# A change to a kernel

A Trainium2 kernel in Tile for eight cores. Each change is traced through the code before it is run; then its result is given, and at the end why.

## The inputs

From the reference program:

~~~python
kernel_name = 'mk_decoder_preln_d1_seqx_r8_fc4bb7'
~~~

The reference program's inputs, by name, type and shape, before any split over the cores:

~~~text
x: bfloat16 [32, 128, 128]
ctx_1024: bfloat16 [32, 77, 128]
L0_attn_Wq: bfloat16 [128, 128]
L0_attn_bq: bfloat16 [128]
L0_attn_Wk: bfloat16 [128, 128]
L0_attn_bk: bfloat16 [128]
L0_attn_Wv: bfloat16 [128, 128]
L0_attn_bv: bfloat16 [128]
L0_attn_Wo: bfloat16 [128, 128]
L0_attn_bo: bfloat16 [128]
L0_attn_m: bfloat16 [16]
L0_xattn_fm_w: bfloat16 [8, 8]
L0_xattn_fm_b: bfloat16 [8]
L0_xattn_fc_w: bfloat16 [128, 256]
L0_xattn_fc_b: bfloat16 [128]
L0_ffn_router_w: bfloat16 [16, 128]
L0_ffn_gate_up_proj: bfloat16 [16, 128, 256]
L0_ffn_down_proj: bfloat16 [16, 128, 128]
L0_ffn_shared_gate_w: bfloat16 [512, 128]
L0_ffn_shared_up_w: bfloat16 [512, 128]
L0_ffn_shared_down_w: bfloat16 [128, 512]
~~~

## The kernel

This version passes the check below. Parts that the changes do not touch are left out, as marked.

~~~python
from contextlib import ExitStack
from concourse import mybir
import concourse.bass as bass
AF = mybir.ActivationFunctionType
ALU = mybir.AluOpType
DT = mybir.dt
AX = mybir.AxisListType
F32, F16, BF16 = DT.float32, DT.float16, DT.bfloat16
B, T, D, H, K = 4, 128, 128, 16, 77
SHIFT_LN2 = 6
SH = SHIFT_LN2 * 0.6931471805599453
SSCALE = 2.0 ** (2 * SHIFT_LN2) / 128.0 ** 0.5
OFFSET = 70.0
def input_shard_spec():
    ax = ("core_a", "core_b", "hbm")
    return {"x": (ax, None, None), "ctx_1024": (ax, None, None)}
def fv(ap, dims, off=0):
    return bass.AP(ap.tensor, ap.offset + off, [ap.ap[0]] + [list(d) for d in dims])
def kernel(tc, ins, outs):
    nc = tc.nc
    ins = {k: v[:] for k, v in ins.items()}
    x, ctxi = ins["x"], ins["ctx_1024"]
    V, S, P, G = nc.vector, nc.scalar, nc.tensor, nc.gpsimd
    out = outs[0][:]
    with tc.sbuf_pool(name="cst", bufs=1) as cp, tc.sbuf_pool(name="wk", bufs=1) as wp, \
# ... lines 26 to 29 left out
        def ct(shape, dt, name):
            return cp.tile(shape, dt, name=name)
        sfx = [""]
        kept = {}
        def kt_(shape, dt, name):
            if name not in kept:
                kept[name] = ct(shape, dt, name)
            return kept[name]
        def wt(shape, dt, name, bufs=2):
            return wp.tile(shape, dt, name=name + sfx[0], bufs=1 if sfx[0] else bufs)
        def pa(shape=(128, 512), dt=F32):
            return ps.tile(list(shape), dt, name="pa", bufs=2, tag="pa")
        def pp():
            return px.tile([128, 2, 512], F32, name="pp", bufs=2, tag="pp")
        def gt(shape=(128, 512), dt=F32):
            return pf[0].tile(list(shape), dt, name="gt", bufs=2, tag="gt")
        def sb(shape=(128, 512), dt=F32):
            return pf[0].tile(list(shape), dt, name="sb", bufs=2, tag="sb")
        def switch_psum():
            early.close()
            pf.append(late.enter_context(tc.psum_pool(name="pf", bufs=1)))
        pm = pa
        xt = [ct([128, 2, D], BF16, f"xt{h}") for h in range(2)]
        wqkv = ct([128, 3 * D], BF16, "wqkv")
# ... lines 54 to 84 left out
        dma(out=wgu[:], in_=ins["L0_ffn_gate_up_proj"].rearrange("e h f -> h e f"))
        dma(out=wdn[:], in_=ins["L0_ffn_down_proj"].rearrange("e f h -> f e h"))
        ones32 = ct([128, 128], F32, "ones32")
        onesr = ct([1, 128], BF16, "onesr")
        nh = ct([128, 4], F32, "nh")
        offc = ct([128, 1], F32, "offc")
        LNN = 4.852030263919617
        nln = ct([1, 1], F32, "nln")
        warm = ct([128, 1], F32, "warm")
        identf = ct([128, 128], F32, "identf")
        idh = ct([128, 128], F16, "idh")
        idb = ct([128, 128], BF16, "idb")
        def consts():
            V.memset(nh[:], -0.5)
            V.memset(ones32[:], 1.0)
            V.memset(onesr[:], 1.0)
            V.memset(offc[:], OFFSET)
            V.memset(nln[:], -0.5 * LNN)
            G.affine_select(out=identf[:], in_=ones32[:], compare_op=ALU.is_equal, fill=0.0, base=0,
                            pattern=[[-1, 128]], channel_multiplier=1)
            for i, n in enumerate(("k", "v"), 1):
                G.dma_start(out=brow[:, i * D:(i + 1) * D], in_=ins[f"L0_attn_b{n}"].unsqueeze(0))
            dma2(out=xt[1][:], in_=xr[:, 2:4, :])
            dma2(out=fmw[:], in_=ins["L0_xattn_fm_w"])
            S.activation(warm[:], nh[:, 0:1], AF.Exp)
            dma2(out=fmb[:], in_=ins["L0_xattn_fm_b"].unsqueeze(0))
            dma2(out=mrow[:], in_=ins["L0_attn_m"].unsqueeze(0))
            V.tensor_copy(idh[:], identf[:])
            V.tensor_copy(idb[:], identf[:])
        hm8 = ct([128, H], F32, "hm8")
# ... lines 115 to 129 left out
        sgT, suT, sdT = [ct([128, 4, D], BF16, n) for n in ("sgT", "suT", "sdT")]
        def prep_pool():
            G.affine_select(out=hm8[:], in_=ones32[:, :H], compare_op=ALU.is_ge, fill=0.0, base=0,
                            pattern=[[-8, H]], channel_multiplier=1)
            G.affine_select(out=hm8[:], in_=hm8[:], compare_op=ALU.is_ge, fill=0.0, base=7,
                            pattern=[[8, H]], channel_multiplier=-1)
            for pr in range(2):
                G.affine_select(out=par8[:, pr, :], in_=ones32[:, :4], compare_op=ALU.is_ge, fill=0.0,
                                base=-16 * pr, pattern=[[-32, 4]], channel_multiplier=1)
                G.affine_select(out=par8[:, pr, :], in_=par8[:, pr, :], compare_op=ALU.is_ge, fill=0.0,
                                base=16 * pr + 15, pattern=[[32, 4]], channel_multiplier=-1)
            G.memset(mSH[:], -SH)
            G.iota(io[:], pattern=[[-1, 16]], base=16, channel_multiplier=0, allow_small_or_imprecise_dtypes=True)
        def prep_vf():
            for h in range(2):
                G.memset(vf[h][:].rearrange("p b h e -> p (b h e)"), 2.0 ** -SHIFT_LN2)
        def prep_par():
            V.tensor_reduce(par[:], par8[:], AX.X, ALU.add)
        scps = {}
        def sc_a():
            sm = ct([1, H], F32, "sm")
            S.activation(sm[:], mrow[:], AF.Tanh, scale=0.5)
            sm3 = ct([1, H], F32, "sm3")
            S.activation(sm3[:], sm[:], AF.Exp, scale=-0.5 * LNN, bias=nln[:])
            scps["sm3"] = sm3
        def sc_p():
            sm3 = scps["sm3"]
            scps[0] = pm()
            P.matmul(scps[0][:, :H], ones32[0:1, :], sm3[:], start=True, stop=True)
        def sc_b():
            hs8 = ct([128, H], F32, "hs8")
            V.tensor_tensor(hs8[:], scps[0][:, :H], hm8[:], ALU.mult)
            G.tensor_copy(maskS[:], fv(hs8[:], [(1, 16), (0, 8)]))
        fwT = ct([8, 16], BF16, "fwT")
        rep = ct([8, 128], BF16, "rep")
        brf = ct([1, 16], F32, "brf")
        def fm_t():
            fwp = scps["fw"] = pm((128, 1024), BF16)
            P.transpose(fwp[:8, :8], fmw[:], idb[:8, :8])
        def fm_a():
            fwp = scps["fw"]
            V.tensor_copy(fwT[:, 0:8], fwp[:8, :8])
            V.tensor_scalar(fwT[:, 8:16], fwp[:8, :8], -1.0, None, ALU.mult)
        def fm_g():
            G.tensor_copy(fv(rep[:], [(8, 16), (1, 8)]), fv(idb[:8, :8], [(0, 16), (1, 8)]))
            G.tensor_copy(brf[:, 0:8], fmb[:])
            G.tensor_scalar(brf[:, 8:16], fmb[:], -1.0, None, ALU.mult)
            G.tensor_copy(browf[:], fv(brf[:], [(0, 16), (1, 16)]))
        def fm_b():
            wfp = pm()
            P.matmul(wfp[:, :16], rep[:], fwT[:], start=True, stop=True, skip_group_check=True)
            P.matmul(wfp[:, 16:17], browf[:, 0:8, :].rearrange("p h e -> p (h e)"), onesr[:, 0:1], start=True, stop=True,
                     skip_group_check=True)
            V.tensor_scalar(bcol[:], wfp[:, 16:17], -SH, None, ALU.add)
            V.tensor_tensor(wf[:], fv(wfp[:], [(0, 16), (1, 16)]), fv(hm8[:], [(1, 16), (0, 16)]), ALU.mult)
        def prep_cxT():
            tp = pa((128, 1024), BF16)
            for b in range(B):
                P.transpose(tp[:, b * 78:b * 78 + 77], cx[:, b, :], idb[:K, :K])
            act_copy(cxT[:], fv(tp[:], [(78, 4), (1, 77)]))
        def prep_k(g):
            kp = pa()
            P.matmul(kp[:, :B * K], wf2[:, g * 128:(g + 1) * 128], cxT[:].rearrange("p b k -> p (b k)"),
                     start=True, stop=True)
            S.activation(kf[g][:].rearrange("p b k -> p (b k)"), kp[:, :B * K], AF.Exp, bias=bcol[:])
        def prep_kd(g):
            km = ct([128, B], F16, f"km{g}")
            V.tensor_reduce(km[:], kf[g][:], AX.X, ALU.max)
            kd = ct([128, B, K], F16, f"kd{g}")
            G.tensor_tensor(kd[:], kf[g][:], fv(km[:], [(1, B), (0, K)]), ALU.subtract)
            return kd
        def prep_kb(g, kd):
            for pr in range(2):
                V.tensor_scalar(kblk[g][:, :, pr, :], kd[:], par[:, pr:pr + 1], None, ALU.mult)
        def prep_v(b2):
            vp = pa()
            P.matmul(vp[:K, :], onesr[:, :K], fv(browf[:], [(0, 2), (1, 256)]), start=True, stop=False,
                     skip_group_check=True)
            for j in range(2):
                b = b2 * 2 + j
                P.matmul(vp[:K, j * 256:(j + 1) * 256], cxT[:, b, :], wf2, start=False, stop=(j == 1),
                         skip_group_check=True)
            S.activation(vf[b2][:, :, :, 0:16], vp[:K, :].rearrange("p (b h e) -> p b h e", b=2, h=16),
                         AF.Exp, bias=mSH[:K, :])
        def prep_fcT():
            tp = pa((128, 1024), BF16)
            for c in range(2):
                P.transpose(tp[:, c * 128:(c + 1) * 128], fcw[:, c * 128:(c + 1) * 128], idb[:])
            P.transpose(tp[:, 256:272], rwt[:], idb[:16, :16])
            S.activation(fcT[:].rearrange("p c f -> p (c f)"), tp[:, 0:256], AF.Copy)
            S.activation(rw[:], tp[:, 256:272], AF.Copy)
        def prep_sw(k, ev=None):
            src, dst, sc = ((sgw[:].rearrange("p c h -> p (c h)"), sgT, 1.0),
                            (suw[:].rearrange("p c h -> p (c h)"), suT, 1.0), (sdw[:], sdT, 1.0))[k]
            tp = sb((128, 1024), BF16) if k else pa((128, 1024), BF16)
            for c in range(4):
                P.transpose(tp[:, c * 128:(c + 1) * 128], src[:, c * 128:(c + 1) * 128], idb[:])
            (ev or act_copy)(dst[:].rearrange("p c f -> p (c f)"), tp[:, 0:512])
        R = [ps.tile([128, 2, D], F32, name=f"R{h}", bufs=1)[:] for h in range(2)]
        def ln_bn(src, name):
            st = wt([128, 2, 6], F32, name + "st")
            for j in range(2):
                V.bn_stats(st[:, j, :], src[:, j, :])
            return st
        def ln_ag(st, name):
            mv = wt([128, 2, 2], F32, name + "mv")
            for j in range(2):
                V.bn_aggr(mv[:, j, :], st[:, j, :])
            return mv
        def ln_stats(src, name):
            st = wt([128, 2, 6], F32, name + "st")
            mv = wt([128, 2, 2], F32, name + "mv")
            for j in range(2):
                V.bn_stats(st[:, j, :], src[:, j, :])
            for j in range(2):
                V.bn_aggr(mv[:, j, :], st[:, j, :])
            return mv
        def rs_pool(mv, name):
            ve = wt([128, 2], F32, name + "lv")
            V.tensor_scalar(ve[:], mv[:, :, 1], 1e-5, None, ALU.add)
            rs = wt([128, 2], F32, name + "rs")
            G.tensor_tensor(rs[:], ve[:], nh[:, :2], ALU.pow)
            return rs
        def ln_norm(src, mv, rs, name):
            xn = wt([128, 2, D], F16, name + "xn")
            for j in range(2):
                V.tensor_scalar(xn[:, j, :], src[:, j, :], mv[:, j, 0:1], rs[:, j:j + 1], ALU.subtract, ALU.mult)
            return xn
        def tposed(src, name, eng=None, o=None, tp=None):
            tp = tp or pa((128, 1024), F16)
            for j in range(2):
                P.transpose(tp[:, j * 128:(j + 1) * 128], src[:, j, :], idh[:])
            if o is None:
                o = wt([128, 256], F16, name)
            (eng or S.copy)(o[:], tp[:, :256])
            return o
        def act_copy(o, i, scale=1.0):
            S.activation(o, i, AF.Copy, scale=scale)
        qks, qTs, mms = {}, {}, {}
        def qk_bias(h):
            qks[h] = pp()
            for j in range(2):
                P.matmul(qks[h][:, j, 0:384], onesr[:], brow[:], start=True, stop=False, skip_group_check=True)
        def at_norm(h):
            mv = ln_stats(xt[h], "l1")
            return mv, rs_pool(mv, "l1")
        def at_xn(h, st):
            return ln_norm(xt[h], st[0], st[1], "l1")
        def at_T(xn):
            return tposed(xn, "xnT", act_copy)
        n2s, vvs, qkhs = {}, {}, {}
        def at_qkv(h, xnT):
            qk = qks[h]
            for j in range(2):
                P.matmul(qk[:, j, 0:384], xnT[:, j * 128:(j + 1) * 128], wqkv[:], start=False, stop=True,
                         skip_group_check=True)
            sq = wt([128, 2, 256], F32, "sq")
            S.activation(sq[:], qk[:, :, 0:256], AF.Square)
            n2s[h] = sq
        n2, rns = {}, {}
        def at_n2(h):
            n2[h] = wt([128, 64], F32, f"n2{h}")
            V.tensor_reduce(n2[h][:], n2s[h][:].rearrange("p b (h d) -> p (b h) d", d=8), AX.X, ALU.add)
        def at_rn():
            n2c, yi, rn = {}, {}, rns
            for h in range(2):
                n2c[h] = wt([128, 64], F32, f"n2c{h}")
                V.tensor_scalar(n2c[h][:], n2[h][:], 1e-24, None, ALU.max)
            for h in range(2):
                yi[h] = wt([128, 64], DT.int32, f"yi{h}")
                V.tensor_scalar(yi[h][:], n2c[h][:].bitcast(DT.int32), -0.5, 1597463007.0, ALU.mult, ALU.add)
                rn[h] = yi[h][:].bitcast(F32)
            t1, t2 = {}, {}
            for st in range(2):
                for h in range(2):
                    t1[h] = wt([128, 64], F32, f"nt1{st}{h}")
                    V.scalar_tensor_tensor(t1[h][:], n2c[h][:], -0.5, rn[h], ALU.mult, ALU.mult)
                for h in range(2):
                    t2[h] = wt([128, 64], F32, f"nt2{st}{h}")
                    V.tensor_tensor(t2[h][:], t1[h][:], rn[h], ALU.mult)
                for h in range(2):
                    r2 = wt([128, 64], F32, f"nr{st}{h}")
                    V.scalar_tensor_tensor(r2[:], t2[h][:], 1.5, rn[h], ALU.add, ALU.mult)
                    rn[h] = r2[:]
        def at_hat(h, k):
            hat = qkhs[h, k] = wt([128, 2, D], F16, f"hat{k}")
            V.tensor_tensor(hat[:].rearrange("p b (h d) -> p b h d", d=8),
                            fv(qks[h][:], [(512, 2), (8, 16), (1, 8)], off=128 * k),
                            fv(rns[h], [(32, 2), (1, 16), (0, 8)], off=16 * k), ALU.mult)
        def at_vv(h):
            vv = wt([128, 2, D], F16, "vv")
            S.activation(vv[:], qks[h][:, :, 256:384], AF.Copy)
            vvs[h] = vv
        stps = {}
        def at_S(h):
            stp = stps[h] = pa()
            for j in range(2):
                P.matmul(stp[:, j * 128:(j + 1) * 128], vvs[h][:, j, :], qkhs[h, 1][:, j, :], start=True, stop=True)
        def at_stm(h):
            stm = wt([128, 2, D], F16, "stm")
            V.tensor_tensor(stm[:], stps[h][:, :256].rearrange("p (b f) -> p b f", b=2),
                            fv(maskS[:], [(0, 2), (1, 128)]), ALU.mult)
            return stm
        def at_qT(h):
            tp = pp()[:].rearrange("p b f -> p (b f)").bitcast(F16)
            qTs[h] = tposed(qkhs[h, 0], None, act_copy, ct([128, 256], F16, f"qT{h}"), tp)
        def at_M(h, stm):
            mp = pa()
            for j in range(2):
                P.matmul(mp[:, j * 128:(j + 1) * 128], stm[:, j, :], wo[:], start=True, stop=True)
            mms[h] = ct([128, 2, D], F16, f"mm{h}")
            S.activation(mms[h][:].rearrange("p b f -> p (b f)"), mp[:, :256], AF.Copy)
        def pairs(h, dst):
            return h == 0 and dst is R[0]
        def add_pairs(b, lhs, off, rhs, start, stop, paired=False):
            for j in range(2):
                ls = fv(lhs, [(1, 64)], off=off + 64 * j) if paired else fv(lhs, [(2, 64)], off=off + j)
                P.matmul(R[0][64 * b:64 * b + 64, j, :], ls, rhs, start=start and j == 0,
                         stop=stop, skip_group_check=True)
        def x_bo(dst, h):
            if pairs(h, dst):
                for b in range(2):
                    add_pairs(b, idb[:], 0, xt[h][:, b, :], start=True, stop=False)
            else:
                P.matmul(dst, idb[:], xt[h][:], start=True, stop=False, skip_group_check=True)
            P.matmul(dst, onesr[:], fv(bo[:], [(0, 2), (1, D)]), start=False, stop=False, skip_group_check=True)
        def attn_add(dst, h):
            for j in range(2):
                if pairs(h, dst):
                    add_pairs(j, qTs[h][:], j * 128, mms[h][:, j, :], start=False, stop=True)
                    continue
                P.matmul(dst[:, j, :], qTs[h][:, j * 128:(j + 1) * 128], mms[h][:, j, :], start=False, stop=True,
                         skip_group_check=True)
        def x_fcb(h):
            P.matmul(R[h], onesr[:], fv(fcb[:], [(0, 2), (1, D)]), start=False, stop=False, skip_group_check=True)
        qf = {}
        def ln2_a(h):
            mv = ln_stats(R[h], "l2")
            return mv, rs_pool(mv, "l2")
        qps = {}
        def ln2_n(h, x1n, ev=None, then=None):
            x1T = tposed(x1n, "x1T", ev or act_copy)
            if then:
                then()
            qp = qps[h] = pa()
            for g in range(2):
                P.matmul(qp[:, g * 256:(g + 1) * 256], wf2[:, g * 128:(g + 1) * 128], x1T[:], start=True, stop=True,
                         skip_group_check=True)
        def ln2_q(h):
            qf[h] = wt([128, 2, 256], F16, "qf")
            S.activation(qf[h][:].rearrange("p g t -> p (g t)"), qps[h][:], AF.Exp, bias=bcol[:])
        pts, ovs, ohs, dcs = {}, {}, {}, {}
        def scores(b, pi, kk, shift=None):
            def q(i, g):
                qg = qf[b // 2][32 * i:32 * i + 32, g, :]
                return fv(qg, [(128, 2), (1, 64)], off=64 * b) if b < 2 else qg[:, (b - 2) * 128:(b - 1) * 128]
            sc = pp()
            for s in range(4):
                g, pr = divmod(s, 2)
                for ii in range(2):
                    i = 2 * pi + ii
                    P.matmul(sc[:K, ii, s * 128:(s + 1) * 128], kk[g][32 * i:32 * i + 32, b, pr, :],
                             q(i, g), start=(s == 0), stop=(shift is None),
                             skip_group_check=True)
            if shift is not None:
                for s in range(4):
                    for ii in range(2):
                        P.matmul(sc[:K, ii, s * 128:(s + 1) * 128], fv(shift[:], [(0, K)], off=4 * (2 * pi + ii) + s),
                                 idh[:], start=False, stop=True, skip_group_check=True)
            pts[b, pi] = wt([K, 8, 128], BF16, "pt", 4)
            if shift is None:
                S.activation(pts[b, pi][:].rearrange("p s t -> p (s t)"), sc[:K, :, :].rearrange("p i c -> p (i c)"),
                             AF.Exp, scale=SSCALE, bias=offc[:K, :])
            else:
                S.activation(pts[b, pi][:].rearrange("p s t -> p (s t)"), sc[:K, :, :].rearrange("p i c -> p (i c)"),
                             AF.Exp, scale=SSCALE)
        def xpv(b, pi):
            if pi == 0:
                ovs[b] = gt() if b == 3 else pa()
            ov = ovs[b]
            for i in (2 * pi, 2 * pi + 1):
                for s in range(4):
                    h = 8 * (s // 2) + 2 * i + s % 2
                    P.matmul(ov[:, h * 17:(h + 1) * 17], pts[b, pi][:, 4 * (i % 2) + s, :], vf[b // 2][:, b % 2, h, :],
                             start=True, stop=True, skip_group_check=True)
        def xnorm(b, part=False):
            ov = ovs[b]
            if b % 2 == 0:
                dcs[b // 2] = wt([128, 2, 16], F32, "dc")
            dc = dcs[b // 2][:, b % 2, :]
            V.tensor_scalar(dc, fv(ov[:], [(17, 16)], off=16), 1e-36, None, ALU.max)
            rc = wt([128, 16], F32, "rc")
            V.reciprocal(rc[:], dc)
            rcs[b] = rc
            if not part:
                xoh(b)
        rcs = {}
        def xoh(b):
            ov, rc = ovs[b], rcs[b]
            oh = wt([128, 16, 16], F16, "oh")
            V.tensor_tensor(oh[:], fv(ov[:], [(17, 16), (1, 16)]), fv(rc[:], [(1, 16), (0, 16)]), ALU.mult)
            ohs[b] = oh
        def xfc(b, ev=None):
            oh = ohs[b]
            ot = pa((128, 1024), F16)
            for g in range(2):
                P.transpose(ot[:, g * 128:(g + 1) * 128], oh[:, g * 8:(g + 1) * 8, :].rearrange("p h e -> p (h e)"),
                            idh[:])
            oT = wt([128, 256], F16, "oT")
            (ev or V.tensor_copy)(oT[:], ot[:, :256])
            oTs[b] = oT
        oTs = {}
        def xadd(b):
            oT = oTs[b]
            for g in range(2):
                if b < 2:
                    add_pairs(b, oT[:], g * 128, fcT[:, g, :], start=False, stop=True, paired=True)
                    continue
                P.matmul(R[b // 2][:, b % 2, :], oT[:, g * 128:(g + 1) * 128], fcT[:, g, :], start=False, stop=True,
                         skip_group_check=True)
        ck = []
        def check_m(h):
            if h == 0:
                ck.append(wt([128, 2], F32, "dm"))
            V.tensor_reduce(ck[0][:, h:h + 1], dcs[h][:].rearrange("p b e -> p (b e)"), AX.X, ALU.min)
        def check_i():
            dm = ck.pop()
            vi = wt([128, 2], F32, "vi")
            V.tensor_scalar(vi[:], dm[:], 1e-34, None, ALU.is_lt)
            ck.append(vi)
        def check_b():
            vi = ck[0]
            cp_ = gt()
            for h in range(2):
                P.matmul(cp_[:1, 0:1], vi[:, h:h + 1], ones32[:, 0:1], start=(h == 0), stop=(h == 1))
            fl = wt([1, 1], DT.int32, "fl")
            V.tensor_scalar(fl[:], cp_[:1, 0:1], 1.0, None, ALU.min)
            return fl
        def redo(fl):
            cnt = nc.values_load(fl[0:1, 0:1], min_val=0, max_val=1)
            with tc.If(cnt > 0):
# ... lines 471 to 484 left out
                with tc.For_i(0, B) as b:
# ... lines 486 to 504 left out
                    for pi in range(2):
                        sc = [gt(), gt()]
                        for s in range(4):
                            g, pr = divmod(s, 2)
                            for ii in range(2):
                                i = 2 * pi + ii
                                P.matmul(sc[ii][:K, s * 128:(s + 1) * 128], kt[g][32 * i:32 * i + 32, pr, :],
                                         q[32 * i:32 * i + 32, g, :], start=(s == 0), stop=False, skip_group_check=True)
                        for s in range(4):
                            for ii in range(2):
                                P.matmul(sc[ii][:K, s * 128:(s + 1) * 128],
                                         fv(negm[:], [(0, K)], off=4 * (2 * pi + ii) + s),
                                         idh[:], start=False, stop=True, skip_group_check=True)
                        pt = wt([K, 8, 128], BF16, "pt")
                        for ii in range(2):
                            S.activation(pt[:, 4 * ii:4 * ii + 4, :].rearrange("p s t -> p (s t)"), sc[ii][:K, :],
                                         AF.Exp, scale=SSCALE)
                        for k in range(8):
                            i, s = 2 * pi + k // 4, k % 4
                            h = 8 * (s // 2) + 2 * i + s % 2
                            P.matmul(ov[:, h * 17:(h + 1) * 17], pt[:, k, :], v[:, h * 17:(h + 1) * 17],
                                     start=True, stop=True, skip_group_check=True)
                    rc = wt([128, 16], F32, "rc")
                    V.reciprocal(rc[:], fv(ov[:], [(17, 16)], off=16))
                    oh = wt([128, 16, 16], F16, "oh")
                    V.tensor_tensor(oh[:], fv(ov[:], [(17, 16), (1, 16)]), fv(rc[:], [(1, 16), (0, 16)]), ALU.mult)
                    ot = pa((128, 1024), F16)
                    for g in range(2):
                        P.transpose(ot[:, g * 128:(g + 1) * 128],
                                    oh[:, g * 8:(g + 1) * 8, :].rearrange("p h e -> p (h e)"), idh[:])
                    V.tensor_copy(oa[:, bass.ds(b, 1), :].rearrange("p b e -> p (b e)"), ot[:, :256])
                for b in range(B):
                    for g in range(2):
                        if b < 2:
                            add_pairs(b, oa[:], b * 256 + g * 128, fcT[:, g, :], start=False, stop=True,
                                      paired=True)
                            continue
                        P.matmul(R[b // 2][:, b % 2, :], oa[:, b, g * 128:(g + 1) * 128], fcT[:, g, :], start=False,
                                 stop=True, skip_group_check=True)
                f_ln(0)
                f_n(0)
                f_T(0)
                f_lg(0)
                f_route(0)
                f_bc(0)
                f_shgu(0, 0)
                f_shgu(0, 1)
                sfx[0] = ""
        F = [{}, {}]
        def f_ln(h):
            mv = ln_stats(R[h], "l3")
            F[h]["st"] = (mv, rs_pool(mv, "l3"))
        def f_n(h):
            F[h]["hn"] = ln_norm(R[h], *F[h]["st"], "l3")
        def f_T(h):
            F[h]["hT"] = tposed(F[h]["hn"], "hT", act_copy, kt_([128, 256], F16, f"hT{h}"),
                                gt((128, 1024), F16) if h == 0 else None)
        def f_lg(h):
            hT = F[h]["hT"]
            lg = gt() if h == 0 else pa()
            for j in range(2):
                P.matmul(lg[:, j * 16:(j + 1) * 16], hT[:, j * 128:(j + 1) * 128], rw[:], start=True, stop=True,
                         skip_group_check=True)
            F[h]["lg"] = lg
        def f_route(h, hooks=()):
            hooks = list(hooks)
            def hook():
                if hooks:
                    hooks.pop(0)()
            lgv = F[h]["lg"][:, :32].rearrange("p (b e) -> p b e", e=16)
            mx = wt([128, 2], F32, "mx")
            V.tensor_reduce(mx[:], lgv, AX.X, ALU.max)
            hook()
            th = wt([128, 2], F32, "th")
            S.activation(th[:], mx[:], AF.Tanh, scale=0.5)
            ei = wt([128, 2, 16], F32, "ei")
            for j in range(2):
                V.scalar_tensor_tensor(ei[:, j, :], lgv[:, j, :], mx[:, j:j + 1], io[:], ALU.is_equal, ALU.mult)
            hook()
            es = wt([128, 4], F16, "es")
            V.tensor_reduce(es[:, 0:2], ei[:], AX.X, ALU.max)
            V.tensor_scalar(es[:, 2:4], th[:], 0.5, 0.5, ALU.mult, ALU.add)
            hook()
            F[h]["es"] = es
        def f_bc(h):
            es = F[h]["es"]
            ep = gt() if h == 0 else pa()
            for j in range(4):
                P.matmul(ep[:, j * 128:(j + 1) * 128], fv(es[:], [(0, 128)], off=j), idh[:], start=(j == 0), stop=True,
                         skip_group_check=True)
            eb = kt_([128, 256], F16, f"eb{h}")
            S.activation(eb[:], ep[:, :256], AF.Copy)
            F[h]["eb"] = eb
            hsT = F[h]["hsT"] = kt_([128, 256], F16, f"hsT{h}")
            V.tensor_tensor(hsT[:], F[h]["hT"][:], ep[:, 256:512], ALU.mult)
            if "mk" not in F[h]:
                F[h]["mk"] = [(wt([128, 3, 256], F16, f"mk{q}"), wt([128, 256], F16, f"mp{q}")) for q in range(4)]
        def f_mask(h, q):
            m3, m1 = F[h]["mk"][q]
            eb = F[h]["eb"]
            V.tensor_scalar(m1[:], eb[:], float(13 - 4 * q), None, ALU.is_equal)
            for k in range(3):
                V.tensor_scalar(m3[:, k, :], eb[:], float(16 - 4 * q - k), None, ALU.is_equal)
        def masked(h, q, src, dt, name):
            m3, m1 = F[h]["mk"][q]
            x3, x1_ = wt([128, 3, 256], dt, name + "3", 4), wt([128, 256], dt, name + "1", 4)
            G.tensor_tensor(x1_[:], m1[:], src[:], ALU.mult)
            V.tensor_tensor(x3[:], m3[:], fv(src[:], [(0, 3), (1, 256)]), ALU.mult)
            return [x3[:, k, :] for k in range(3)] + [x1_[:]]
        def f_gu(h):
            F[h]["gu"] = [gt() for _ in range(h + 1)]
        def f_xm(h, q):
            F[h]["xe", q] = masked(h, q, F[h]["hsT"], F16, "xe")
        def f_xe(h, q, part=(0, 1, 2, 3)):
            xe, gu = F[h]["xe", q], F[h]["gu"]
            if h == 1:
                ks = [(k, t) for k in (0, 1, 2, 3) for t in range(2)] if q < 3 else [(k, t) for t in range(2) for k in range(4)]
                for k, t in ks:
                    e = 4 * q + k
                    for j in range(2):
                        P.matmul(gu[t][:, j * 128:(j + 1) * 128], wgu[:, e, j * 128:(j + 1) * 128],
                                 xe[k][:, t * 128:(t + 1) * 128], start=(e == 0 and j == 0), stop=(e == 15),
                                 skip_group_check=True)
                return
            gu = gu[0]
            for i in part:
                k = (3, 0, 1, 2)[i]
                e = 4 * q + k
                for j in range(2):
                    P.matmul(gu[:, j * 256:(j + 1) * 256], wgu[:, e, j * 128:(j + 1) * 128], xe[k],
                             start=(q == 0 and i == 0 and j == 0), stop=(q == 3 and i == 3), skip_group_check=True)
        def glu_act(g, u, shape, name):
            sl, uc = [wt(shape, BF16, name + t, 4) for t in "su"]
            S.activation(sl[:], g, AF.Silu)
            S.activation(uc[:], u, AF.Copy)
            return sl, uc
        def glu_mul(su, shape, name, eng):
            hh = wt(shape, BF16, name + "h", 8)
            eng.tensor_tensor(hh[:], su[0][:], su[1][:], ALU.mult)
            return hh
        def f_shgu(h, c, bank=None):
            hT = F[h]["hT"]
            if ("sg", c) not in F[h]:
                F[h]["sg", c] = (bank or sb)()
            sg = F[h]["sg", c]
            for j, w in ((0, sgT), (1, suT)):
                P.matmul(sg[:, j * 256:(j + 1) * 256], w[:, c, :], hT[:], start=True, stop=True,
                         skip_group_check=True)
        def f_sha(h, c):
            sg = F[h]["sg", c]
            F[h]["sa", c] = glu_act(sg[:, 0:256], sg[:, 256:512], [128, 256], "sh")
        def f_shm(h, c, eng):
            F[h]["sh", c] = glu_mul(F[h]["sa", c], [128, 256], "sh", eng)
        def f_shd(h, c):
            hh = F[h]["sh", c]
            for j in range(2):
                P.matmul(R[h][:, j, :], hh[:, j * 128:(j + 1) * 128], sdT[:, c, :], start=False,
                         stop=False, skip_group_check=True)
        def f_ga(h):
            gu = F[h]["gu"][0]
            F[h]["ga"] = glu_act(gu[:, 0:256], gu[:, 256:512], [128, 256], "rh")
        def f_gm(h):
            F[h]["rh"] = glu_mul(F[h]["ga"], [128, 256], "rh", V)
        def f_hm(h, q):
            F[h]["he", q] = masked(h, q, F[h]["rh"], BF16, "he")
        def f_he(h, q):
            he = F[h]["he", q]
            for k in range(4):
                e = 4 * q + k
                for j in range(2):
                    P.matmul(R[h][:, j, :], he[k][:, j * 128:(j + 1) * 128], wdn[:, e, :], start=False,
                             stop=(e == 15), skip_group_check=True)
        last = {}
        def f_split():
            last["r"] = wt([128, D], F32, "rres", 1)
            V.tensor_copy(last["r"][:], R[1][:, 1, :])
            last["acc"] = sb()
        def f_shd1(c, j):
            o = R[1][:, 0, :] if j == 0 else last["acc"][:, :D]
            P.matmul(o, F[1]["sh", c][:, j * 128:(j + 1) * 128], sdT[:, c, :], start=(j == 1 and c == 0), stop=False,
                     skip_group_check=True)
        def f_glu1(j):
            gu = F[1]["gu"][j]
            sl, rh = wt([128, 128], BF16, "rs1"), wt([128, 128], BF16, "rh1")
            S.activation(sl[:], gu[:, 0:128], AF.Silu)
            V.tensor_tensor(rh[:], gu[:, 128:256], sl[:], ALU.mult)
            F[1]["rh", j] = rh
        def f_hm1(q, j):
            m3, m1 = F[1]["mk"][q]
            rh = F[1]["rh", j]
            x3, x1_ = wt([128, 3, 128], BF16, "hx3", 8), wt([128, 128], BF16, "hx1", 8)
            cols = slice(j * 128, (j + 1) * 128)
            (G if q < 3 - 2 * j else V).tensor_tensor(x1_[:], m1[:, cols], rh[:], ALU.mult)
            V.tensor_tensor(x3[:], m3[:, :, cols], fv(rh[:], [(0, 3), (1, 128)]), ALU.mult)
            F[1]["hx", q, j] = [x3[:, k, :] for k in range(3)] + [x1_[:]]
        def f_he1(q, j):
            o = R[1][:, 0, :] if j == 0 else last["acc"][:, :D]
            for k, he in enumerate(F[1]["hx", q, j]):
                e = 4 * q + k
                P.matmul(o, he, wdn[:, e, :], start=False, stop=(e == 15), skip_group_check=True)
        def gather(y, name, nb):
            every = ct([128, 8, nb, D], BF16, name)
            with tc.collective(replica_groups=[list(range(8))], shared_outs=[every[:]], sems=1) as cc:
                (recv,) = cc.sems
                cc.remote_dma_broadcast_einops(every[:].rearrange("p r b f -> p r (b f)"),
                                               y[:].rearrange("p b f -> p (b f)"), remote_sem=recv,
                                               repeat="R p f -> S p R f")
                cc.wait_inc(recv, 16, acquire=[every[:]])
            return every
        ov_ = out.rearrange("(r b) t f -> t r b f", r=8)
        def f_y0():
            last["y"] = wt([128, 2, D], BF16, "y")
            S.activation(last["y"][:], R[0], AF.Copy)
        def f_out0():
            every = gather(last["y"], "every0", 2)
            nc.sync.dma_start(out=out.rearrange("(r n b) (q j) f -> n (b q) r (j f)", r=8, n=2, j=2)[0],
                              in_=every[:].rearrange("p r j f -> p r (j f)"))
        def f_y1(j):
            y = last["y", j] = wt([128, 1, D], BF16, f"y1{j}")
            if j == 0:
                S.activation(y[:, 0, :], R[1][:, 0, :], AF.Copy)
            else:
                V.tensor_tensor(y[:, 0, :], last["acc"][:, :D], last["r"][:], ALU.add)
        def f_out1(j):
            every = gather(last["y", j], f"every1{j}", 1)
            nc.sync.dma_start(out=ov_[:, :, 2 + j, :], in_=every[:, :, 0, :])
        ET = mybir.EngineType
        with tc.manual_schedule(engines={ET.PE, ET.Activation, ET.DVE, ET.Pool}):
# ... lines 733 to 745 left out
            fm_t()
            at_qkv(0, T0)
            fm_a()
            fm_b()
            at_qkv(1, T1)
            at_n2(0)
            at_n2(1)
            prep_cxT()
            x_bo(R[0], 0)
            sc_a()
            prep_k(0)
            prep_k(1)
            sc_p()
            x_bo(R[1], 1)
            at_rn()
            sc_b()
            at_vv(0)
            at_vv(1)
            prep_v(0)
            at_hat(0, 1)
            at_S(0)
            at_hat(1, 1)
            at_S(1)
            st0 = at_stm(0)
            at_M(0, st0)
            at_hat(0, 0)
            at_qT(0)
            st1 = at_stm(1)
            at_M(1, st1)
            at_hat(1, 0)
            attn_add(R[0], 0)
# ... lines 777 to 780 left out
            prep_sw(0)
            prep_v(1)
            kd1 = prep_kd(1)
            b1 = ln_bn(R[1], "l2")
            x10 = ln_norm(R[0], *m0, "l2")
            mv1 = ln_ag(b1, "l2")
            m1 = (mv1, rs_pool(mv1, "l2"))
            prep_kb(0, kd0)
            ln2_n(0, x10, None, prep_fcT)
            ln2_q(0)
            prep_kb(1, kd1)
            x11 = ln_norm(R[1], *m1, "l2")
            x_fcb(0)
            scores(0, 0, kblk)
# ... lines 795 to 797 left out
            xpv(0, 0)
            ln2_q(1)
            scores(1, 1, kblk)
            xpv(0, 1)
            xnorm(0)
            scores(2, 0, kblk)
            xpv(1, 0)
            xfc(0)
            xpv(1, 1)
            scores(2, 1, kblk)
            xnorm(1)
            scores(3, 0, kblk)
            xadd(0)
            xfc(1)
            scores(3, 1, kblk)
            xadd(1)
            xpv(2, 0)
            x_fcb(1)
            xpv(2, 1)
            f_ln(0)
            switch_psum()
            xpv(3, 0)
            xpv(3, 1)
            xnorm(2, True)
            f_n(0)
            f_T(0)
            xnorm(3, True)
            xoh(2)
            prep_sw(1)
            f_lg(0)
            xfc(2, act_copy)
            xoh(3)
            f_shgu(0, 0)
            f_route(0, [lambda: check_m(0), lambda: check_m(1), check_i])
            xadd(2)
            xfc(3, V.tensor_copy)
            fl = check_b()
            f_bc(0)
            xadd(3)
            f_shgu(0, 1)
        redo(fl)
        with tc.manual_schedule(engines={ET.PE, ET.Activation, ET.DVE, ET.Pool}):
            f_shgu(0, 2, gt)
            f_shgu(0, 3, pa)
            f_gu(0)
            f_mask(0, 0)
            f_xm(0, 0)
            f_xe(0, 0)
            for c in range(4):
                f_sha(0, c)
            f_shm(0, 0, G)
            f_ln(1)
            f_mask(0, 1)
            f_xm(0, 1)
            f_shm(0, 1, G)
            f_n(1)
            prep_sw(2)
            f_xe(0, 1, (1, 2))
            f_T(1)
            f_xe(0, 1, (3, 0))
            f_mask(0, 2)
            f_xm(0, 2)
            f_lg(1)
            f_xe(0, 2)
            f_shm(0, 2, G)
            f_mask(0, 3)
            f_xm(0, 3)
            f_route(1)
            f_shm(0, 3, G)
            f_xe(0, 3, (0, 1))
            f_bc(1)
            f_xe(0, 3, (2, 3))
            f_shgu(1, 0)
            f_shgu(1, 1)
            f_shd(0, 0)
            f_shd(0, 1)
            f_mask(1, 0)
            f_xm(1, 0)
            f_ga(0)
            f_gm(0)
            f_gu(1)
            f_xe(1, 0)
            f_sha(1, 0)
            f_sha(1, 1)
            f_hm(0, 0)
            f_shd(0, 2)
            f_shd(0, 3)
            f_he(0, 0)
            f_hm(0, 1)
            f_he(0, 1)
            f_hm(0, 2)
            f_he(0, 2)
            f_hm(0, 3)
            f_he(0, 3)
            f_mask(1, 1)
            f_xm(1, 1)
            f_y0()
            f_out0()
            f_xe(1, 1)
            f_mask(1, 2)
            f_xm(1, 2)
            f_xe(1, 2)
            f_mask(1, 3)
            f_xm(1, 3)
            for c in range(2):
                f_shm(1, c, G)
            f_split()
            f_xe(1, 3)
            f_glu1(0)
            f_glu1(1)
            f_shgu(1, 2)
            f_shgu(1, 3, pa)
            f_sha(1, 2)
            f_sha(1, 3)
            for c in range(2):
                f_shd1(c, 0)
                f_shd1(c, 1)
            for q in range(4):
                f_hm1(q, 0)
                f_he1(q, 0)
                if q == 2:
                    for c in range(2, 4):
                        f_shm(1, c, V)
                        f_shd1(c, 0)
                        f_shd1(c, 1)
            f_y1(0)
            f_hm1(0, 1)
            f_he1(0, 1)
            f_out1(0)
            for q in range(1, 4):
                f_hm1(q, 1)
                f_he1(q, 1)
            f_y1(1)
            f_out1(1)
~~~

## The check

Each version is built for the chip and then run in the instruction-level simulator with its race detector on. The run must end, and the outputs must be finite and agree with the reference within bounds. A version can fail by a data race, a semaphore race, a deadlock, NaN or inf, wrong values, a read of memory that it has not written, or a refusal by the build. The simulator fills memory that was never written with NaN and refuses most reads of bytes that still belong to an earlier tile. Tile gives a tile its slot at its first write; tiles of one tag take their slots in the order in which the code first writes them, while other ready work may be reordered; a deadlock over slots is found when the kernel is built.

## Change 1, to the kernel above

~~~diff
--- before.py
+++ after.py
@@ -94,6 +94,8 @@
         identf = ct([128, 128], F32, "identf")
         idh = ct([128, 128], F16, "idh")
         idb = ct([128, 128], BF16, "idb")
+        nex = ct([128, 4], F32, "nex")
+        one = ct([128, 1], F32, "one")
         def consts():
             V.memset(nh[:], -0.5)
             V.memset(ones32[:], 1.0)
@@ -139,6 +141,8 @@
                 G.affine_select(out=par8[:, pr, :], in_=par8[:, pr, :], compare_op=ALU.is_ge, fill=0.0,
                                 base=16 * pr + 15, pattern=[[32, 4]], channel_multiplier=-1)
             G.memset(mSH[:], -SH)
+            G.memset(one[:], 1.0)
+            G.iota(nex[:], pattern=[[4, 4]], base=-13, channel_multiplier=0, allow_small_or_imprecise_dtypes=True)
             G.iota(io[:], pattern=[[-1, 16]], base=16, channel_multiplier=0, allow_small_or_imprecise_dtypes=True)
         def prep_vf():
             for h in range(2):
@@ -412,12 +416,14 @@
                     h = 8 * (s // 2) + 2 * i + s % 2
                     P.matmul(ov[:, h * 17:(h + 1) * 17], pts[b, pi][:, 4 * (i % 2) + s, :], vf[b // 2][:, b % 2, h, :],
                              start=True, stop=True, skip_group_check=True)
-        def xnorm(b, part=False):
+        def xnorm(b, part=False, hooks=()):
             ov = ovs[b]
             if b % 2 == 0:
                 dcs[b // 2] = wt([128, 2, 16], F32, "dc")
             dc = dcs[b // 2][:, b % 2, :]
             V.tensor_scalar(dc, fv(ov[:], [(17, 16)], off=16), 1e-36, None, ALU.max)
+            for hk in hooks:
+                hk()
             rc = wt([128, 16], F32, "rc")
             V.reciprocal(rc[:], dc)
             rcs[b] = rc
@@ -549,6 +555,12 @@
                 f_bc(0)
                 f_shgu(0, 0)
                 f_shgu(0, 1)
+                keep = F[1]["st"]
+                f_ln(1)
+                for a, b in zip(keep, F[1]["st"]):
+                    V.tensor_copy(a[:], b[:])
+                F[1]["st"] = keep
+                S.activation(warm[:], nh[:, 0:1], AF.Silu)
                 sfx[0] = ""
         F = [{}, {}]
         def f_ln(h):
@@ -556,6 +568,14 @@
             F[h]["st"] = (mv, rs_pool(mv, "l3"))
         def f_n(h):
             F[h]["hn"] = ln_norm(R[h], *F[h]["st"], "l3")
+        def f_na(h):
+            mv, rs = F[h]["st"]
+            nm = wt([128, 2], F32, "l3nm")
+            G.tensor_tensor(nm[:], mv[:, :, 0], rs[:], ALU.mult)
+            G.tensor_scalar(nm[:], nm[:], -1.0, None, ALU.mult)
+            xn = F[h]["hn"] = wt([128, 2, D], F16, "l3xn")
+            for j in range(2):
+                S.activation(xn[:, j, :], R[h][:, j, :], AF.Identity, scale=rs[:, j:j + 1], bias=nm[:, j:j + 1])
         def f_T(h):
             F[h]["hT"] = tposed(F[h]["hn"], "hT", act_copy, kt_([128, 256], F16, f"hT{h}"),
                                 gt((128, 1024), F16) if h == 0 else None)
@@ -581,28 +601,33 @@
             for j in range(2):
                 V.scalar_tensor_tensor(ei[:, j, :], lgv[:, j, :], mx[:, j:j + 1], io[:], ALU.is_equal, ALU.mult)
             hook()
-            es = wt([128, 4], F16, "es")
-            V.tensor_reduce(es[:, 0:2], ei[:], AX.X, ALU.max)
-            V.tensor_scalar(es[:, 2:4], th[:], 0.5, 0.5, ALU.mult, ALU.add)
+            es, scr = wt([128, 2], F16, "es"), wt([128, 2], F16, "scr")
+            V.tensor_scalar(scr[:], th[:], 0.5, 0.5, ALU.mult, ALU.add)
+            V.tensor_reduce(es[:], ei[:], AX.X, ALU.max)
             hook()
-            F[h]["es"] = es
+            F[h]["es"], F[h]["scr"] = es, scr
         def f_bc(h):
-            es = F[h]["es"]
-            ep = gt() if h == 0 else pa()
-            for j in range(4):
-                P.matmul(ep[:, j * 128:(j + 1) * 128], fv(es[:], [(0, 128)], off=j), idh[:], start=(j == 0), stop=True,
-                         skip_group_check=True)
+            ep, sp = gt() if h == 0 else pa(), pa()
+            for o, src in ((ep, F[h]["es"]), (sp, F[h]["scr"])):
+                for j in range(2):
+                    P.matmul(o[:, j * 128:(j + 1) * 128], fv(src[:], [(0, 128)], off=j), idh[:], start=True, stop=True,
+                             skip_group_check=True)
             eb = kt_([128, 256], F16, f"eb{h}")
             S.activation(eb[:], ep[:, :256], AF.Copy)
             F[h]["eb"] = eb
             hsT = F[h]["hsT"] = kt_([128, 256], F16, f"hsT{h}")
-            V.tensor_tensor(hsT[:], F[h]["hT"][:], ep[:, 256:512], ALU.mult)
+            V.tensor_tensor(hsT[:], F[h]["hT"][:], sp[:, :256], ALU.mult)
             if "mk" not in F[h]:
                 F[h]["mk"] = [(wt([128, 3, 256], F16, f"mk{q}"), wt([128, 256], F16, f"mp{q}")) for q in range(4)]
-        def f_mask(h, q):
+        def f_mask(h, q, on_act=False):
             m3, m1 = F[h]["mk"][q]
             eb = F[h]["eb"]
-            V.tensor_scalar(m1[:], eb[:], float(13 - 4 * q), None, ALU.is_equal)
+            if on_act:
+                sq = wt([128, 256], F16, "msq")
+                S.activation(sq[:], eb[:], AF.Square, bias=nex[:, q:q + 1])
+                S.activation(m1[:], sq[:], AF.Relu, scale=-1.0, bias=one[:])
+            else:
+                V.tensor_scalar(m1[:], eb[:], float(13 - 4 * q), None, ALU.is_equal)
             for k in range(3):
                 V.tensor_scalar(m3[:, k, :], eb[:], float(16 - 4 * q - k), None, ALU.is_equal)
         def masked(h, q, src, dt, name):
@@ -677,7 +702,7 @@
         last = {}
         def f_split():
             last["r"] = wt([128, D], F32, "rres", 1)
-            V.tensor_copy(last["r"][:], R[1][:, 1, :])
+            S.activation(last["r"][:], R[1][:, 1, :], AF.Copy)
             last["acc"] = sb()
         def f_shd1(c, j):
             o = R[1][:, 0, :] if j == 0 else last["acc"][:, :D]
@@ -755,13 +780,13 @@
             sc_a()
             prep_k(0)
             prep_k(1)
+            at_vv(0)
+            at_vv(1)
+            prep_v(0)
             sc_p()
             x_bo(R[1], 1)
             at_rn()
             sc_b()
-            at_vv(0)
-            at_vv(1)
-            prep_v(0)
             at_hat(0, 1)
             at_S(0)
             at_hat(1, 1)
@@ -807,79 +832,84 @@
             scores(2, 1, kblk)
             xnorm(1)
             scores(3, 0, kblk)
+            xfc(1)
             xadd(0)
-            xfc(1)
+            xadd(1)
             scores(3, 1, kblk)
-            xadd(1)
             xpv(2, 0)
             x_fcb(1)
             xpv(2, 1)
             f_ln(0)
+            S.activation(warm[:], nh[:, 0:1], AF.Silu)
             switch_psum()
             xpv(3, 0)
             xpv(3, 1)
             xnorm(2, True)
             f_n(0)
             f_T(0)
-            xnorm(3, True)
-            xoh(2)
+            xnorm(3, True, [lambda: check_m(0), lambda: check_m(1)])
+            check_i()
+            xoh(3)
             prep_sw(1)
             f_lg(0)
+            xfc(3, act_copy)
+            fl = check_b()
+            xoh(2)
+            f_route(0)
+            xadd(3)
             xfc(2, act_copy)
-            xoh(3)
             f_shgu(0, 0)
-            f_route(0, [lambda: check_m(0), lambda: check_m(1), check_i])
+            f_bc(0)
             xadd(2)
-            xfc(3, V.tensor_copy)
-            fl = check_b()
-            f_bc(0)
-            xadd(3)
+            f_ln(1)
             f_shgu(0, 1)
         redo(fl)
         with tc.manual_schedule(engines={ET.PE, ET.Activation, ET.DVE, ET.Pool}):
             f_shgu(0, 2, gt)
             f_shgu(0, 3, pa)
             f_gu(0)
+            f_na(1)
+            f_T(1)
             f_mask(0, 0)
             f_xm(0, 0)
-            f_xe(0, 0)
+            f_xe(0, 0, (1, 2, 3, 0))
             for c in range(4):
                 f_sha(0, c)
+                if c == 1:
+                    f_lg(1)
             f_shm(0, 0, G)
-            f_ln(1)
             f_mask(0, 1)
             f_xm(0, 1)
+            f_xe(0, 1, (1, 2, 3, 0))
             f_shm(0, 1, G)
-            f_n(1)
+            f_mask(0, 2, True)
+            f_xm(0, 2)
+            f_xe(0, 2, (1, 2, 3, 0))
+            f_shm(0, 2, G)
+            f_route(1)
+            f_bc(1)
             prep_sw(2)
-            f_xe(0, 1, (1, 2))
-            f_T(1)
-            f_xe(0, 1, (3, 0))
-            f_mask(0, 2)
-            f_xm(0, 2)
-            f_lg(1)
-            f_xe(0, 2)
-            f_shm(0, 2, G)
-            f_mask(0, 3)
+            f_mask(0, 3, True)
             f_xm(0, 3)
-            f_route(1)
             f_shm(0, 3, G)
-            f_xe(0, 3, (0, 1))
-            f_bc(1)
-            f_xe(0, 3, (2, 3))
             f_shgu(1, 0)
             f_shgu(1, 1)
+            f_sha(1, 0)
+            f_sha(1, 1)
             f_shd(0, 0)
             f_shd(0, 1)
+            f_xe(0, 3, (1, 2, 3, 0))
             f_mask(1, 0)
             f_xm(1, 0)
             f_ga(0)
             f_gm(0)
             f_gu(1)
             f_xe(1, 0)
-            f_sha(1, 0)
-            f_sha(1, 1)
             f_hm(0, 0)
+            f_shgu(1, 2)
+            f_shgu(1, 3)
+            f_sha(1, 2)
+            f_sha(1, 3)
             f_shd(0, 2)
             f_shd(0, 3)
             f_he(0, 0)
@@ -889,37 +919,33 @@
             f_he(0, 2)
             f_hm(0, 3)
             f_he(0, 3)
-            f_mask(1, 1)
+            f_mask(1, 1, True)
             f_xm(1, 1)
             f_y0()
+            f_shm(1, 0, G)
             f_out0()
             f_xe(1, 1)
-            f_mask(1, 2)
+            f_mask(1, 2, True)
             f_xm(1, 2)
+            f_shm(1, 1, G)
             f_xe(1, 2)
-            f_mask(1, 3)
+            f_mask(1, 3, True)
             f_xm(1, 3)
-            for c in range(2):
-                f_shm(1, c, G)
+            f_shm(1, 2, V)
+            f_shm(1, 3, V)
             f_split()
             f_xe(1, 3)
             f_glu1(0)
+            f_hm1(0, 0)
+            f_hm1(1, 0)
             f_glu1(1)
-            f_shgu(1, 2)
-            f_shgu(1, 3, pa)
-            f_sha(1, 2)
-            f_sha(1, 3)
-            for c in range(2):
+            f_hm1(2, 0)
+            f_hm1(3, 0)
+            for c in range(4):
                 f_shd1(c, 0)
                 f_shd1(c, 1)
             for q in range(4):
-                f_hm1(q, 0)
                 f_he1(q, 0)
-                if q == 2:
-                    for c in range(2, 4):
-                        f_shm(1, c, V)
-                        f_shd1(c, 0)
-                        f_shd1(c, 1)
             f_y1(0)
             f_hm1(0, 1)
             f_he1(0, 1)
~~~

### Trace

1. Hunks in order.
- New constants `nex` [128,4] and `one` [128,1], F32; `prep_pool` fills both on Pool.
- `xnorm` gains hooks between the max and the reciprocal.
- `redo` recomputes `f_ln(1)`, copies into the kept tiles, and runs a Silu into `warm`.
- New `f_na`: Pool products, then two Identity activations reading R[1].
- `f_route` splits `es` into `es` and `scr`, each [128,2]; `f_bc` now uses two PSUM tiles, `ep` (gt or pa) and `sp` (pa).
- `f_mask` gains a ScalarE path; `f_split` copies on ScalarE.
- `prep_v(0)` and `at_vv` move earlier; `xfc(1)` moves before `xadd(0)`.
- The tail order before `redo` changes: `check_i`, `xoh(3)`, `xfc(3)`, `check_b`, `xoh(2)`, and `f_ln(1)` comes before `redo`.
- After `redo` the order changes, and every `f_xe(0, q, ...)` uses the part `(1, 2, 3, 0)`.

2. Constants. `nex` gets base -13, step 4: -13, -9, -5, -1. In `f_mask`, `Square(eb + nex)` followed by `Relu(1 - sq)` gives 1 only at eb = 13-4q. eb is an integer 1..16, so the largest square is 225, exact in F16. All are SBUF operands. This agrees with the `is_equal` form it replaces.

3. Early moves. `prep_v(0)` reads `browf`, `cxT` and `wf2`; `prep_cxT()` and `prep_k` use the last two ahead of its new place, and `fm_b` already reads `browf`. Its pa tile is emptied by its own activation, and `sc_p` takes a pa slot afterwards. The places where `prep_pool` and `prep_vf` are called are left out.

4. Does the new `xfc(1)` order run out of pa slots? The first writes are ov0, ov1, ot0, ot1, ov2. ot0 takes ov0's slot after `xnorm(0)`; ot1 takes ot0's after the copy, which precedes it; ov2 takes ov1's after `xnorm(1)`. No circular wait.

5. Tail before `redo`. gt order: ov3, the hT transpose, lg, cp_, ep. ov3 is last read by `xoh(3)`, which now precedes `f_lg(0)`; the transpose is emptied by ScalarE. So lg and cp_ find slots. `ep` needs lg or cp_ released: `f_route(0)` and `check_b`, both earlier on VectorE. pa: ov2 stays live until `xoh(2)`, while ot3 uses ot1's slot; ot2 and `sp` follow after releases already issued. `check_m(1)` runs as a hook after both halves of `dcs[1]` are written. These close.

6. `f_bc`. Each of `ep` and `sp` gets two matmuls with `start=True` on columns 0-127 and 128-255. By the Trainium skill's PSUM page a starting matmul clears bits, not data, so the first half survives the second start. `fv(src[:], [(0, 128)], off=j)` stays within two columns. Reads cover columns 0-255 only, all written.

7. `redo`. `keep = F[1]["st"]` exists because `f_ln(1)` runs before `redo(fl)`, after `xadd(3)`, `xadd(2)` and `x_fcb(1)`, so R[1] is complete. With `bufs=1` under the suffix, the second `l3` tiles need those of `f_ln(0)` released, and `f_n(0)` has read them by then. Part of `redo` is left out.

8. `f_na(1)`: nm = -(mean × rs), and rs × R + nm is the normalised value. The Pool operands are SBUF; ScalarE reads PSUM, which is legal.

9. The gathered gate/up matmuls for h = 0. The unchanged lines are `k = (3, 0, 1, 2)[i]` and `start=(q == 0 and i == 0 and j == 0)`. Before, `f_xe(0, 0)` used part (0,1,2,3), so i = 0 was first. Now the call is `f_xe(0, 0, (1, 2, 3, 0))`. Is the start still the first matmul?
- Trip 1: i=1, k=0, e=0, j=0 and 1, start False.
- Trip 2: i=2, k=1, e=1, start False.
- Trip 3: i=3, k=2, e=2, start False.
- Trip 4: i=0, k=3, e=3: j=0 start True, j=1 start False.
The start comes on the seventh of eight matmuls.

10. Effect. The gu tile is [128,512] F32, one 2 KiB bank: j=0 writes columns 0-255, j=1 columns 256-511. The Trainium skill's PSUM page says a starting matmul clears the written bits of the whole bank for its quadrants and overwrites its own output, and a matmul without start overwrites where the bit is clear. M is 128, so all quadrants clear. At trip 4, j=0 replaces columns 0-255 with expert 3's product; j=1 finds clear bits and replaces columns 256-511. The sums of experts 0, 1 and 2 are gone. q = 1, 2, 3 have no start and accumulate on expert 3.

11. What reaches the output? Each token has one expert, selected by mask. For an h = 0 token routed to experts 0, 1 or 2, every surviving product has a masked zero input, so gate and up are 0, `silu(0) * 0` is 0, and `f_he` adds nothing. Its routed contribution is missing from R[0], `f_y0` and the output. Other tokens are right. The values are finite.

12. Do trips 1 to 3 fail earlier? They add without a start onto what the slot's earlier gt tile left, where bits are set. Whether the simulator counts that as a forbidden read is open; the bits govern the add, and trip 4 overwrites all 512 columns, so nothing stale survives to `f_ga`. A refusal is possible but less supported than lost sums.

13. Remaining slots. After `redo`, gt holds sg(0,2) and gu; `f_gu(1)` comes after `f_sha(0,2)` and `f_ga(0)`. pa holds sg(0,3), then hT1, lg(1), then ep and sp after `f_sha(0,3)` and `f_route(1)`. sb: `prep_sw(2)`, sg(1,0..3) and `acc` each follow the activation that frees a slot. The four `shs`/`shu` buffers are freed by `f_shm(0, c)` before `f_sha(1, c)`; `hx3` needs eight and has eight. `f_xe(1, 0)` starts at e=0, j=0 per tile, which is first. No deadlock found.

14. Weighing. The misplaced start is certain on every schedule, because matmuls land in PSUM in issue order. It drops three of sixteen experts for half the tokens. The forecast is wrong values; an objection to accumulating onto an earlier tile's bytes ranks second, and a bound loose enough to hide the loss third.

Verdict before the run: it gives wrong values (chance of passing: 6 in 100).

### Result

The version read memory that it had not written, or went out of bounds.

~~~text
concourse.bass_interp.WorkerFailure: Worker process crashed during simulation: 1 (exit code 1), 2 (exit code 1), 3 (exit code 1), 4 (exit code 1), 5 (exit code 1), 6 (exit code 1), 7 (exit code 1), 8 (exit code 1)
Worker 1 raised RuntimeError: Attempt to read data for psum tensor gt_987 (id: 67) accessed memory that's potentially conflicting with
- gt_692 (line 45, id: 43)
(The other workers' errors are in this exception's `raised`, and on stderr.)
~~~

## Trying a fix

Steps 9 and 12 found this fault. `gt_987` fits the h = 0 gate/up tile `gu`: its first matmul carries no start, so it accumulates, which reads bytes still belonging to the earlier `gt_692`. The start must follow the order in `part`; the patch moves the stop with it.

~~~diff
--- before.py
+++ after.py
@@ -658,5 +658,6 @@
                 for j in range(2):
                     P.matmul(gu[:, j * 256:(j + 1) * 256], wgu[:, e, j * 128:(j + 1) * 128], xe[k],
-                             start=(q == 0 and i == 0 and j == 0), stop=(q == 3 and i == 3), skip_group_check=True)
+                             start=(q == 0 and i == part[0] and j == 0), stop=(q == 3 and i == part[-1]),
+                             skip_group_check=True)
         def glu_act(g, u, shape, name):
             sl, uc = [wt(shape, BF16, name + t, 4) for t in "su"]
~~~

Every h = 0 call now passes one whole `part`, so start falls on expert 0, j = 0, the first write of `gu`, and stop on expert 15. The j = 1 half finds cleared bits and overwrites. The patch adds no tile or instruction. The remaining risk is a second fault that the crash hid: a race around the recomputed statistics in `redo`, or wrong values from the new ScalarE masks. Neither is visible in the printed lines. Chance of passing: 90 in 100.

The patched version passed the check.

The run confirms that the patched version passes the whole check; it was not run on a chip. The patch cures the fault: the starting matmul is again the first one issued into `gu`, so the bank is neither read stale nor cleared late. It gives up nothing of the change, and the part order `(1, 2, 3, 0)` stays. The `stop` hunk was never tested alone, so the run does not prove it necessary.

## Why change 1 failed

The deciding rule is in the Trainium skill's PSUM page: without a start, a matmul adds to what lies there wherever the written bit is set. Adding reads the bank, and the check refuses most reads of bytes that still belong to an earlier tile, this one among them. Before the change, `f_xe(0, 0)` used the default `part=(0, 1, 2, 3)`, so i = 0 came first and carried the start.

On a chip (not run there) the late start replaces columns 0-255, j = 1 then overwrites 256-511 on cleared bits, and experts 0, 1 and 2 are lost. The stale bytes vanish with them.

The trace in hindsight. Steps 9 to 11 hold on recount. Step 12 is where the forecast went wrong: "Whether the simulator counts that as a forbidden read is open". The check states that the simulator refuses most reads of bytes that still belong to an earlier tile, and an accumulating matmul onto set bits is such a read. The step went on to reason about which values survive to `f_ga`, as if a read mattered only when its result was kept.

Step 14 then ranked lost sums first because the misplaced start is "certain on every schedule". That is true of the start, but it does not put lost sums ahead of the refusal: the stale read comes from the same line, six matmuls sooner, and before any output is compared.

The patched version has neither the stale read nor the lost sums, since one flag carries both.

To carry over. When a change reorders the matmuls of an accumulation group, check that the one with `start` is still issued first into its bank. If it is not, the matmuls ahead of it add wherever the written bits are still set; where those bytes still belong to the slot's earlier tile, expect the adds to be reported as reads of that tile before any wrong value is compared.
